# A change to a kernel

A Trainium2 kernel in Tile. Each change is traced through the code before it is run; then its result is given, and at the end why.

## The inputs

From the reference program:

~~~python
kernel_name = 'mk_adj_resnorm_d2_adj_256_610800'
def setup_inputs(seed: int = 0):
    np.random.seed(seed)
    _w = jnp.asarray
    def _rec_inputs():
        import jax
        import jax.numpy as jnp
        _gk = jax.random.key(seed)
        x = -0.0005207 + 1.001 * jax.random.normal(jax.random.fold_in(_gk, 1), (8, 2048, 256), jnp.float32)
        _a = jax.random.bernoulli(jax.random.fold_in(_gk, 2), 0.0078125, (2048, 2048))
        _a = jnp.logical_or(_a, jnp.swapaxes(_a, -1, -2))
        _a = jnp.logical_or(_a, jnp.eye(2048, dtype=bool))
        adj = _a.astype(jnp.int32)
        return x, adj
    x, adj = _rec_inputs()
    def _L0_gnn_setup():
        import jax, jax.numpy as jnp
        import numpy as np
        import math
        CHUNK = 256
        NUM_HEADS = 4
        EPS = 1e-05
        key = jax.random.key(seed)
        ks = jax.random.split(key, 12)
        B, N, F = (4, 2048, 256)
        x = jax.random.normal(ks[0], (B, N, F), dtype=jnp.float32)
        adj_matrix = jax.random.randint(ks[1], (N, N), 0, 2, dtype=jnp.int32)
        s = 1.0 / math.sqrt(F)
        Wq = jax.random.normal(ks[2], (F, F), dtype=jnp.float32) * s
        bq = jnp.zeros((F,), dtype=jnp.float32)
        Wk = jax.random.normal(ks[3], (F, F), dtype=jnp.float32) * s
        bk = jnp.zeros((F,), dtype=jnp.float32)
        Wv = jax.random.normal(ks[4], (F, F), dtype=jnp.float32) * s
        bv = jnp.zeros((F,), dtype=jnp.float32)
        Wo = jax.random.normal(ks[5], (F, F), dtype=jnp.float32) * s
        bo = jnp.zeros((F,), dtype=jnp.float32)
        gamma = jnp.ones((F,), dtype=jnp.float32)
        beta = jnp.zeros((F,), dtype=jnp.float32)
        return {'x': x, 'adj_matrix': adj_matrix, 'Wq': Wq, 'bq': bq, 'Wk': Wk, 'bk': bk, 'Wv': Wv, 'bv': bv, 'Wo': Wo, 'bo': bo, 'gamma': gamma, 'beta': beta}
    _L0_gnn_all = _L0_gnn_setup()
    _L0_gnn_in = {k: v for k, v in _L0_gnn_all.items() if k in ('Wq', 'bq', 'Wk', 'bk', 'Wv', 'bv', 'Wo', 'bo', 'gamma', 'beta', )}
    del _L0_gnn_all
    def _L1_gnn_setup():
        import jax, jax.numpy as jnp
        import numpy as np
        B, N, IN_F = (8, 1024, 256)
        N_H, D_F = (4, 64)
        NEG_SLOPE = 0.2
        key = jax.random.key(seed)
        k1, k2, k3, k4 = jax.random.split(key, 4)
        h = jax.random.normal(k1, (B, N, IN_F), dtype=jnp.float32)
        adj = jax.random.randint(k2, (N, N), 0, 2, dtype=jnp.int32)
        W = jax.random.normal(k3, (IN_F, N_H * D_F), dtype=jnp.float32) * IN_F ** (-0.5)
        a = jax.random.normal(k4, (N_H, 2 * D_F), dtype=jnp.float32) * D_F ** (-0.5)
        return {'h': h, 'adj': adj, 'W': W, 'a': a}
    _L1_gnn_all = _L1_gnn_setup()
    _L1_gnn_in = {k: v for k, v in _L1_gnn_all.items() if k in ('W', 'a', )}
    del _L1_gnn_all
    return {
        "x": x,
        "adj": adj,
        "L0_gnn_Wq": _L0_gnn_in["Wq"],
        "L0_gnn_bq": _L0_gnn_in["bq"],
        "L0_gnn_Wk": _L0_gnn_in["Wk"],
        "L0_gnn_bk": _L0_gnn_in["bk"],
        "L0_gnn_Wv": _L0_gnn_in["Wv"],
        "L0_gnn_bv": _L0_gnn_in["bv"],
        "L0_gnn_Wo": _L0_gnn_in["Wo"],
        "L0_gnn_bo": _L0_gnn_in["bo"],
        "L0_gnn_gamma": _L0_gnn_in["gamma"],
        "L0_gnn_beta": _L0_gnn_in["beta"],
        "L1_gnn_W": _L1_gnn_in["W"],
        "L1_gnn_a": _L1_gnn_in["a"],
    }
~~~

## The kernel

This version passes the check below. Parts that the changes do not touch are left out, as marked.

~~~python
from contextlib import ExitStack
import concourse.bass as bass
import concourse.tile as tile
from concourse import mybir
from concourse.masks import make_identity
from concourse._compat import with_exitstack
F32 = mybir.dt.float32
BF16 = mybir.dt.bfloat16
I32 = mybir.dt.int32
I8 = mybir.dt.int8
U8 = mybir.dt.uint8
AF = mybir.ActivationFunctionType
ALU = mybir.AluOpType
AX = mybir.AxisListType
P = 128
CH = 512
# ... lines 17 to 36 left out
):
    nc = tc.nc
    B, N, F = x.shape
    H, D = a_src.shape
    NT = N // P
    NCH = N // CH
    KC = F // P
    HP = H // 2
    D1 = D + 1
    EPS = 1e-5
    SLOPE = 0.2
    CHUNK = 256
    NK = N // CHUNK
    KT = CHUNK // P
    QT = CH // P
# ... lines 52 to 54 left out
    assert D == 64 and KC == HP and 2 * D == P and sum(BANKS) == NT
    SQ = 32
    QS = HP * NK
    SLOTS = NCH * QS
    UNITS = [(m, h) for m in range(len(BANKS)) for h in range(H)]
# ... lines 60 to 81 stand in the diff
                mybir.EngineType.PE,
                mybir.EngineType.Activation,
                mybir.EngineType.DVE,
                mybir.EngineType.Pool,
                mybir.EngineType.SP,
            }
# ... lines 88 to 96 stand in the diff
    vaug = big.tile([P, NT, H, D1], F32, tag="vaug", name="vaug")
    clipD = [tc.dram_tile([P, NT, CH], I8, name=f"clipD{q}") for q in range(NCH)]
    edgeD = [tc.dram_tile([P, NT, n * P], U8, name=f"edgeD{m}") for m, n in enumerate(BANKS)]
    rowD = tc.dram_tile([B, H, N], F32, name="rowD")
    x1D = tc.dram_tile([B, N, F], F32, name="x1D")
    ctxD = tc.dram_tile([B, N, F], F32, name="ctxD")
# ... lines 103 to 106 left out
    def weights(ap, name):
        t = consts.tile([P, KC, F], F32, tag=name, name=name)
        nc.scalar.dma_start(out=t, in_=ap.rearrange("(c p) f -> p c f", p=P))
        return t
    def column(ap, name):
        t = consts.tile([P, KC], F32, tag=name, name=name)
        nc.scalar.dma_start(out=t, in_=ap.rearrange("(c p) -> p c", p=P))
        return t
    def row(ap, name):
        t = consts.tile([P, F], F32, tag=name, name=name)
# ... lines 117 to 121 left out
    wq_sb = weights(wqT, "wq_sb")
    bq_sb = column(bq, "bq_sb")
# ... lines 124 to 128 left out
    w1_sb = consts.tile([P, KC, F + 2 * H], F32, tag="w1_sb", name="w1_sb")
    nc.scalar.dma_start(out=w1_sb[:, :, :F], in_=w1.rearrange("(c p) f -> p c f", p=P))
    nhalf = consts.tile([P, QT], F32, tag="nhalf", name="nhalf")
    nc.gpsimd.memset(nhalf, -0.5)
    nc.gpsimd.memset(vaug[:, :, :, D:D1], 1.0)
    aa = []
    for a in (a_src, a_dst):
        a_sb = small.tile([P, F], F32, tag="acc", name="a_sb")
        nc.scalar.dma_start(out=a_sb, in_=a.rearrange("h d -> (h d)").partition_broadcast(P))
        aa.append(a_sb)
    def finish_constants():
        for k, a_sb in enumerate(aa):
            for c in range(KC):
                wa = small.tile([P, F], F32, tag="ee", name="wa")
                nc.vector.tensor_mul(wa, w1_sb[:, c, :F], a_sb)
                nc.vector.tensor_reduce(
                    w1_sb[:, c, F + k * H : F + (k + 1) * H],
                    wa.rearrange("p (h d) -> p h d", h=H),
# ... lines 147 to 153 stand in the diff
                lhsT=bv_sb[:, c : c + 1].to_broadcast([P, P]),
                rhs=wo_sb[:, c, :],
                start=(c == 0),
                stop=(c == KC - 1),
            )
        nc.vector.scalar_tensor_tensor(
# ... lines 160 to 165 stand in the diff
            outgoing.pop(0)()
    class Masks:
        def __init__(self):
            self.pieces = [
                (QT * q + u, m) for q in range(NCH) for m in range(len(BANKS)) for u in range(QT)
            ]
            self.raw, self.bits, self.done = [], [], []
            self.next = 0
        def step(self):
            send()
            if self.next < len(self.pieces):
                t, m = self.pieces[self.next]
                n, j0 = BANKS[m], FIRST[m]
                araw = ep.tile([P, WIDE * P], I32, tag="e", name="araw")
                nc.sync.dma_start(
                    out=araw[:, : n * P], in_=adj[t * P : (t + 1) * P, j0 * P : (j0 + n) * P]
                )
                self.raw.append((t, m, araw))
                self.next += 1
            if self.bits:
                t, m, ab = self.bits.pop(0)
                self.turn(t, m, ab)
            if len(self.raw) > 2 or (self.raw and self.next == len(self.pieces)):
                t, m, araw = self.raw.pop(0)
                w = BANKS[m] * P
                ab = small.tile([P, WIDE * P], BF16, tag="hh", name="ab")
                nc.vector.tensor_scalar(ab[:, :w], araw[:, :w], 0, None, ALU.not_equal)
                self.bits.append((t, m, ab))
        def left(self):
# ... lines 195 to 201 stand in the diff
            nc.vector.tensor_scalar(clip[:, :n], pm[:, :n], 2 * CLIP, -CLIP, ALU.mult, ALU.add)
            edge = small.tile([P, WIDE, P], U8, tag="hp", name="edge")
            nc.scalar.copy(edge[:, :n], pm[:, :n])
            q, u = t // QT, t % QT
            mi = max(k for k in range(len(BANKS)) if FIRST[k] <= t)
            at = (t - FIRST[mi]) * P
            def stores():
                nc.sync.dma_start(
                    out=clipD[q][:, j0 : j0 + n, u * P : (u + 1) * P], in_=clip[:, :n]
                )
                nc.sync.dma_start(out=edgeD[mi][:, j0 : j0 + n, at : at + P], in_=edge[:, :n])
            outgoing.append(stores)
    def by_node(dram, b, g):
        return dram[b, g * CH : (g + 1) * CH, :].rearrange("(t p) f -> p t f", p=P)
    def load_x(b, g, name):
        t = blocks.tile([P, QT, F], F32, tag="xb", name=name)
        nc.sync.dma_start(out=t, in_=by_node(x, b, g))
        return t
    def load_squares(dst, src):
        for c in range(src.shape[1] // P):
# ... lines 222 to 228 left out
        t = blocks.tile([P, KC, CH], F32, tag="xb", name=name)
        load_squares(t, dram[b, g * CH : (g + 1) * CH, :])
        return t
    def turned(t, name):
        dst = blocks.tile([P, KC, CH], F32, tag="xT", name=name)
        nc.vector.transpose(dst.rearrange("p c n -> p (c n)"), t.rearrange("p c n -> p (c n)"))
        return dst
    def transposed(src, name, copy=nc.scalar.copy):
        dst = blocks.tile([P, KC, CH], F32, tag="xT", name=name)
        pt = two_banks([P, KC, CH], "pt")
        for c in range(KC):
            for k in range(QT):
                nc.tensor.transpose(
                    pt[:, c, k * P : (k + 1) * P], src[:, k, c * P : (c + 1) * P], identf
                )
        copy(dst, pt)
        return dst
    def project(b, g):
        cols = slice(g * CH, (g + 1) * CH)
        st = {}
        def load():
            st["x"] = load_turned(x, b, g, "xp") if b else load_x(b, g, "xp")
        def turn():
            if b:
# ... lines 253 to 268 stand in the diff
                        stop=(kc == KC - 1),
# ... lines 270 to 276 stand in the diff
            for u in range(QT):
                for kc in range(KC):
                    nc.tensor.matmul(
                        pv[:, u, :],
                        lhsT=st["xT"][:, kc, u * P : (u + 1) * P],
                        rhs=wv_sb[:, kc, :],
                        start=(kc == 0),
                        stop=(kc == KC - 1),
                    )
            nc.scalar.copy(
                vaug[:, QT * g : QT * (g + 1), :, :D],
                pv.rearrange("p t (h d) -> p t h d", h=H),
            )
        return [
            load,
# ... lines 292 to 298 stand in the diff
    def load_slab(s):
        q, hp, c = where[s]
# ... lines 301 to 309 stand in the diff
            t = KT * c + u
            ps = two_banks([P, 2, CH], "ps")
            for k in range(2):
                rows = slice(k * D, (k + 1) * D)
                nc.tensor.matmul(
                    ps[:, k, :],
                    lhsT=kT[rows, hp, t * P : (t + 1) * P],
                    rhs=qT[rows, hp, cols],
                    start=True,
# ... lines 319 to 324 stand in the diff
            nc.vector.scalar_tensor_tensor(
                pr,
                pss[u],
                -CLIP,
                slab[:, u, :].unsqueeze(1).to_broadcast([P, 2, CH]),
# ... lines 330 to 332 left out
            probs[s].append(pr)
    def exps(s, u):
        pr = probs[s][u]
        nc.scalar.activation(pr, pr, AF.Exp, scale=0.125)
    def product(s, k, alone):
        q, hp, c = where[s]
        if k == 0:
            raws[s] = small.tile([P, 2, QT, D1], F32, tag="raw", name="raw")
        pool, tag = (psL, "psL") if alone and k else (psC, "psC")
        pc = pool.tile([P, QT, D1], F32, tag=tag, name="pc")
        for i in range(QT):
            for u in range(KT):
                for z in range(2):
                    nc.tensor.matmul(
                        pc[z * D : (z + 1) * D, i, :],
                        lhsT=probs[s][u][:, k, i * P + z * D : i * P + (z + 1) * D],
                        rhs=vaug[:, KT * c + u, 2 * hp + k, :],
                        start=(u == 0),
                        stop=(u == KT - 1),
                    )
        nc.scalar.copy(raws[s][:, k], pc)
    def normalize(s):
        q, hp, c = where[s]
        raw = raws.pop(s)
        del probs[s]
        rd = small.tile([P, 2, QT, 1], F32, tag="rd", name="rd")
        nc.vector.reciprocal(rd, raw[:, :, :, D:D1])
        if c == 0:
            accs[q, hp] = small.tile([P, QT, 2, D], F32, tag="acc", name="acc")
        accv = accs[q, hp].rearrange("p t k d -> p k t d")
        part = accv
        if c:
            part = small.tile([P, 2, QT, D], F32, tag="part", name="part", bufs=1)
        nc.gpsimd.tensor_mul(part, raw[:, :, :, :D], rd.to_broadcast([P, 2, QT, D]))
        if c:
            nc.gpsimd.tensor_add(accv, accv, part)
    sums = {}
    def send_context(b, q, hp):
        acc = accs.pop((q, hp))
        cols = slice(hp * P, (hp + 1) * P)
        nc.scalar.dma_start(
            out=by_node(ctxD, b, q)[:, :, cols], in_=acc.rearrange("p t k d -> p t (k d)")
        )
    def load_context(b, q, hp):
        t = small.tile([P, 1, CH], F32, tag="ctx", name="ctx", bufs=1)
        load_squares(t, ctxD[b, q * CH : (q + 1) * CH, hp * P : (hp + 1) * P])
        sums[q, hp] = t
    def turn_context(q, hp):
# ... lines 381 to 387 stand in the diff
            )
        nc.scalar.copy(qT[:, hp, q * CH : (q + 1) * CH], pt)
    class Norm:
        def __init__(self, src, name):
            self.src, self.name = src, name
            self.mv = small.tile([P, QT, 2], F32, tag="mv", name="mv_" + name)
        def stats(self, ks):
            sts = []
            for k in ks:
                st = small.tile([P, 6], F32, tag="st", name="st_" + self.name, bufs=4)
                nc.vector.bn_stats(st, self.src[:, k, :])
                sts.append(st)
            for k, st in zip(ks, sts):
                nc.vector.bn_aggr(self.mv[:, k, :], st)
            if ks[-1] == QT - 1:
                self.rs = small.tile([P, QT], F32, tag="rs", name="rs_" + self.name)
                self.off = small.tile([P, QT], F32, tag="off", name="off_" + self.name)
                nc.vector.tensor_scalar(self.rs, self.mv[:, :, 1], EPS, None, ALU.add)
                nc.vector.tensor_scalar(self.off, self.mv[:, :, 0], -1.0, None, ALU.mult)
                nc.gpsimd.tensor_tensor(self.rs, self.rs, nhalf, ALU.pow)
                nc.gpsimd.tensor_mul(self.off, self.off, self.rs)
        def apply(self, dst):
            for k in range(QT):
                nc.scalar.activation(
                    dst[:, k, :],
                    self.src[:, k, :],
                    AF.Identity,
                    bias=self.off[:, k : k + 1],
                    scale=self.rs[:, k : k + 1],
                )
    class Between:
# ... lines 419 to 425 stand in the diff
        def shift(self):
            row = beta_sb.unsqueeze(1).to_broadcast([P, QT, F])
            nc.vector.tensor_add(self.r, self.r, row)
        def output(self, us):
            n = len(us)
# ... lines 431 to 437 stand in the diff
                    nc.tensor.matmul(
                        po[:, k, :],
                        lhsT=qT[:, c, t * P : (t + 1) * P],
                        rhs=wo_sb[:, c, :],
                        start=(c == 0),
                        stop=(c == KC - 1),
                    )
            self.po = po
        def add(self, us):
            here = slice(us[0], us[0] + len(us))
            nc.vector.tensor_add(self.y[:, here, :], self.po, self.r[:, here, :])
            if us[0] == 0:
                self.a = Norm(self.y, "a")
        def scale(self):
            row = gamma_sb.unsqueeze(1).to_broadcast([P, QT, F])
# ... lines 453 to 456 left out
        def finish(self):
            self.b2.apply(self.y)
            nc.scalar.dma_start(out=by_node(x1D, self.b, self.g), in_=self.y)
        def load(self):
            self.t = load_turned(x1D, self.b, self.g, "x1t")
        def turn(self):
            self.x1T = turned(self.t, "x1T")
        def turn_all(self):
            self.x1T = transposed(self.y, "x1T")
# ... lines 466 to 472 stand in the diff
                for c in range(KC):
                    nc.tensor.matmul(
                        pw[:, k, : F + 2 * H],
                        lhsT=self.x1T[:, c, u * P : (u + 1) * P],
                        rhs=w1_sb[:, c, :],
                        start=(c == 0),
                        stop=(c == KC - 1),
                    )
            nc.scalar.copy(
                self.waug[:, t : t + n, :, :D],
                pw[:, :, :F].rearrange("p k (h d) -> p k h d", h=H),
            )
# ... lines 485 to 513 stand in the diff
        topb = top.unsqueeze(2).to_broadcast([P, H, NT])
        ed = small.tile([P, H, NT], F32, tag="ed", name="ed", bufs=1)
        gd = small.tile([P, H, NT], F32, tag="gd", name="gd")
# ... lines 517 to 528 stand in the diff
                rhs=identf[:H, :H],
                start=True,
                stop=True,
            )
            nc.vector.tensor_copy(top, pb[:, :H])
            nc.vector.tensor_add(s, s, topb)
            nc.vector.tensor_scalar(s, s, FAR, None, ALU.min)
            nc.scalar.activation(s, s, AF.Exp, scale=1.0 - SLOPE)
            nc.vector.tensor_sub(d, d, topb)
            nc.vector.tensor_scalar(d, d, -FAR, None, ALU.max)
# ... lines 539 to 545 stand in the diff
            nc.scalar.dma_start(out=rowD[b].rearrange("h (t p) -> (h t) p", p=P), in_=flat)
            nc.gpsimd.tensor_copy(waug[:, :, :, D], ed.rearrange("p h t -> p t h"))
            for h in range(H):
                nc.gpsimd.tensor_mul(
                    waug[:, :, h, :D],
                    waug[:, :, h, :D],
                    ed[:, h, :].unsqueeze(2).to_broadcast([P, NT, D]),
                )
        return gd, [most, spread, rows]
    class Layer1:
        def __init__(self, b, gd, waug):
# ... lines 557 to 559 left out
            self.tail = []
# ... lines 561 to 563 left out
        def load_row(self, n):
            if n < len(UNITS):
                m, h = UNITS[n]
                srow = small.tile([P, WIDE * P], F32, tag="srow", name="srow")
# ... lines 568 to 572 left out
        def load_edge(self, k):
            n, jg = k // (NT // JG), k % (NT // JG)
            if n < len(UNITS):
                m, _ = UNITS[n]
# ... lines 577 to 582 left out
        def make(self):
# ... lines 584 to 604 left out
        def use(self):
            k = self.used
            n, j = k // NT, k % NT
            m, h = UNITS[n]
            if j == 0:
                self.pa = psL.tile([P, CH], F32, tag="psL", name="pa")
            e = self.e.pop(k)
            for i in range(BANKS[m]):
                for z in range(2):
                    nc.tensor.matmul(
                        self.pa[z * D : (z + 1) * D, i * D1 : (i + 1) * D1],
                        lhsT=e[:, i * P + z * D : i * P + (z + 1) * D],
                        rhs=self.waug[:, j, h, :],
                        start=(j == 0 and i == 0),
                        stop=(j == NT - 1 and i == BANKS[m] - 1),
                        skip_group_check=True,
                    )
# ... lines 622 to 627 stand in the diff
                    self.tail.pop(0)
# ... lines 629 to 647 stand in the diff
                ee,
                1.0,
                hp,
# ... lines 651 to 656 stand in the diff
                self.make()
                self.use()
    class Close:
        def __init__(self, b, g):
            self.b, self.g = b, g
            self.h = h1[:, QT * g : QT * (g + 1), :]
            self.x = blocks.tile([P, QT, F], F32, tag="xb", name="x1g")
            nc.sync.dma_start(out=self.x, in_=by_node(x1D, b, g))
        def add(self):
# ... lines 666 to 674 stand in the diff
        def do(self, s, beside=True, behind=True):
            for g, step in self.table.get(s, ()):
                if step == "load" and behind:
                    self.of[g] = Close(self.b, g)
                elif step == "finish" and behind:
                    self.of[g].finish()
                elif step == "add" and beside:
                    self.of[g].add()
                elif step == "stats" and beside:
                    self.of[g].n.stats((0, 1, 2, 3))
    masks = Masks()
    groups = [project(0, g) for g in range(NCH)]
    groups[0][0]()
    groups[1][0]()
    for _ in range(2):
        masks.step()
    groups[0][1]()
    for g in range(NCH):
        _, _, keys, values, queries = groups[g]
        keys()
        masks.step()
        values()
        masks.step()
        if g + 1 < NCH:
            groups[g + 1][1]()
        if g + 2 < NCH:
            groups[g + 2][0]()
        queries()
        masks.step()
        if g == 1:
            finish_constants()
    CLOSING = {
        -1: [(0, "load")],
        0: [(0, "add"), (1, "load")],
        1: [(0, "stats")],
        2: [(0, "finish")],
        3: [(1, "add"), (2, "load")],
        4: [(1, "stats")],
        5: [(1, "finish")],
        7: [(2, "add"), (3, "load")],
        8: [(2, "stats")],
        10: [(2, "finish")],
        11: [(3, "add")],
        12: [(3, "stats")],
        13: [(3, "finish")],
    }
    CLOSING_ALONE = {
        -1: [(0, "load"), (1, "load")],
        1: [(0, "add")],
        2: [(0, "stats"), (1, "add")],
        3: [(1, "stats")],
        4: [(0, "finish"), (2, "load")],
        5: [(1, "finish"), (3, "load")],
        7: [(2, "add")],
        8: [(2, "stats"), (3, "add")],
        9: [(3, "stats")],
        10: [(2, "finish")],
        11: [(3, "finish")],
    }
    ENDING = {
        25: [(0, "load")],
        28: [(0, "add")],
        29: [(0, "stats")],
        31: [(0, "finish")],
        46: [(1, "load")],
        49: [(1, "add")],
        50: [(1, "stats")],
        52: [(1, "finish")],
        SLOTS - 1: [(2, "load"), (3, "load")],
        SLOTS: [(2, "add"), (2, "stats"), (3, "add"), (3, "stats"), (2, "finish"), (3, "finish")],
    }
    lower = None
    for b in range(B):
# ... lines 748 to 825 stand in the diff
        def ctx():
            context(NCH - 1, 1)
        steps = [
            lambda: group.bias(),
            lambda: group.output(every),
            lambda: group.add(every),
            lambda: (group.shift(), group.a.stats(every)),
            lambda: group.a.apply(group.y),
            lambda: (group.scale(), group.again(), group.b2.stats(every)),
            lambda: group.finish(),
            lambda: group.turn_all(),
            lambda: group.values((0, 1)),
            lambda: group.values((2, 3)),
        ]
# ... lines 840 to 858 stand in the diff
            piece()
        send()
        lower = Layer1(b, gd, waug)
    closing, ending = Closing(B - 2, CLOSING_ALONE), Closing(B - 1, ENDING)
    closing.do(-1)
    for _ in range(STEP):
        lower.make()
    for s in range(SLOTS + 1):
        send()
        if s < SLOTS:
            lower.step()
        else:
            lower.rest(4)
        closing.do(s)
        ending.do(s)
    send()
def kernel(**inputs):
# ... lines 876 to 880 left out
    D = pick("L1_gnn_a").shape[1] // 2
# ... lines 882 to 911 left out
~~~

## The check

Each version is built for the chip and then run in the instruction-level simulator with its race detector on. The run must end, and the outputs must be finite and agree with the reference within bounds. A version can fail by a data race, a semaphore race, a deadlock, NaN or inf, wrong values, a read of memory that it has not written, or a refusal by the build. The simulator fills memory that was never written with NaN and refuses most reads of bytes that still belong to an earlier tile. Tile gives a tile its slot at its first write; tiles of one tag take their slots in the order in which the code first writes them, while other ready work may be reordered; a deadlock over slots is found when the kernel is built.

## Change 1, to the kernel above

~~~diff
--- before.py
+++ after.py
@@ -60,22 +60,23 @@
     FIRST = [sum(BANKS[:m]) for m in range(len(BANKS))]
     TILES = len(UNITS) * NT
     STEP = TILES // SLOTS
-    LATE = 14
+    LATE = 16
     WIDE = max(BANKS)
-    JG = 4
-    assert TILES == STEP * SLOTS and NT % JG == 0
+    JG = 2
+    PART = 2
+    assert TILES == STEP * SLOTS == 3 * PART * SLOTS // 2 and NT % JG == 0
+    assert LATE * STEP % NT == 0 and LATE % 2 == 0
     consts = ctx.enter_context(tc.tile_pool(name="consts", bufs=1))
     big = ctx.enter_context(tc.tile_pool(name="big", bufs=1))
-    prp = ctx.enter_context(tc.tile_pool(name="prp", bufs=4))
+    prp = ctx.enter_context(tc.tile_pool(name="prp", bufs=6))
     ep = ctx.enter_context(tc.tile_pool(name="ep", bufs=4))
     slabs = ctx.enter_context(tc.tile_pool(name="slabs", bufs=4))
-    edges = ctx.enter_context(tc.tile_pool(name="edges", bufs=3))
+    edges = ctx.enter_context(tc.tile_pool(name="edges", bufs=4))
     blocks = ctx.enter_context(tc.tile_pool(name="blocks", bufs=2))
     small = ctx.enter_context(tc.tile_pool(name="small", bufs=2))
     psA = ctx.enter_context(tc.tile_pool(name="psA", bufs=1, space=bass.MemoryType.PSUM))
     psC = ctx.enter_context(tc.tile_pool(name="psC", bufs=1, space=bass.MemoryType.PSUM))
-    psL = ctx.enter_context(tc.tile_pool(name="psL", bufs=2, space=bass.MemoryType.PSUM))
-    psM = ctx.enter_context(tc.tile_pool(name="psM", bufs=1, space=bass.MemoryType.PSUM))
+    psL = ctx.enter_context(tc.tile_pool(name="psL", bufs=1, space=bass.MemoryType.PSUM))
     ctx.enter_context(
         tc.manual_schedule(
             engines={
@@ -88,9 +89,9 @@
         )
     )
     turn_of = [0]
-    def two_banks(shape, name):
-        turn_of[0] ^= 1
-        return psA.tile(shape, F32, tag=f"psA{turn_of[0]}", name=name)
+    def two_banks(shape, name, dtype=F32):
+        turn_of[0] = (turn_of[0] + 1) % 3
+        return psA.tile(shape, dtype, tag=f"psA{turn_of[0]}", name=name)
     qT = big.tile([P, KC, N], F32, tag="qT", name="qT")
     kT = big.tile([P, KC, N], F32, tag="kT", name="kT")
     h1 = big.tile([P, NT, F], F32, tag="h1", name="h1")
@@ -147,7 +148,7 @@
                     AX.X,
                     ALU.add,
                 )
-        pb0 = psM.tile([P, CH], F32, tag="psM", name="pb0")
+        pb0 = two_banks([P, CH], "pb0")
         for c in range(KC):
             nc.tensor.matmul(
                 pb0[:, :F],
@@ -160,6 +161,7 @@
             bo_sb, pb0[:, :F], float(NK), bo_sb, op0=ALU.mult, op1=ALU.add
         )
         nc.vector.tensor_sub(beta_sb, beta_sb, bo_sb)
+    every = tuple(range(QT))
     outgoing = []
     def send():
         while outgoing:
@@ -195,7 +197,7 @@
             return self.next < len(self.pieces) or self.raw or self.bits
         def turn(self, t, m, ab):
             n, j0 = BANKS[m], FIRST[m]
-            pm = psL.tile([P, WIDE, P], BF16, tag="psL", name="pm")
+            pm = two_banks([P, WIDE, P], "pm", BF16)
             for k in range(n):
                 nc.tensor.transpose(pm[:, k, :], ab[:, k * P : (k + 1) * P], identb)
             clip = small.tile([P, WIDE, P], I8, tag="ee", name="clip")
@@ -253,16 +255,12 @@
                 st["xT"] = turned(st["x"], "xT")
             else:
                 st["xT"] = transposed(st["x"], "xT", nc.vector.tensor_copy)
-        def linear(dst, w, bias, apart=False):
-            if apart:
-                pps = [psL.tile([P, CH], F32, tag="psL", name="pp") for _ in range(KC)]
-            else:
-                pp = two_banks([P, KC, CH], "pp")
-                pps = [pp[:, c, :] for c in range(KC)]
+        def linear(dst, w, bias):
+            pp = two_banks([P, KC, CH], "pp")
             for c in range(KC):
                 for kc in range(KC):
                     nc.tensor.matmul(
-                        pps[c],
+                        pp[:, c, :],
                         lhsT=w[:, kc, c * P : (c + 1) * P],
                         rhs=st["xT"][:, kc, :],
                         start=(kc == 0),
@@ -270,7 +268,7 @@
                     )
             for c in range(KC):
                 nc.scalar.activation(
-                    dst[:, c, cols], pps[c], AF.Identity, bias=bias[:, c : c + 1]
+                    dst[:, c, cols], pp[:, c, :], AF.Identity, bias=bias[:, c : c + 1]
                 )
         def values():
             pv = two_banks([P, QT, F], "pv")
@@ -292,7 +290,7 @@
             turn,
             lambda: linear(kT, wk_sb, bk_sb),
             values,
-            lambda: linear(qT, wq_sb, bq_sb, b > 0 and g == NCH - 1),
+            lambda: linear(qT, wq_sb, bq_sb),
         ]
     where = [(s // QS, s % QS // NK, s % NK) for s in range(SLOTS)]
     slab_of, probs, raws, accs = {}, {}, {}, {}
@@ -301,9 +299,9 @@
         slab = slabs.tile([P, KT, CH], I8, tag="slab", name="slab")
         nc.sync.dma_start(out=slab, in_=clipD[q][:, KT * c : KT * (c + 1), :])
         slab_of[s] = slab
+    scored = {}
     def scores(s):
         q, hp, c = where[s]
-        slab = slab_of.pop(s)
         cols = slice(q * CH, (q + 1) * CH)
         pss = []
         for u in range(KT):
@@ -319,6 +317,9 @@
                     stop=True,
                 )
             pss.append(ps)
+        scored[s] = pss
+    def clip(s):
+        pss, slab = scored.pop(s), slab_of.pop(s)
         probs[s] = []
         for u in range(KT):
             pr = prp.tile([P, 2, CH], F32, tag="pr", name="pr")
@@ -381,7 +382,7 @@
         nc.vector.transpose(qT[:, hp, q * CH : (q + 1) * CH], sums.pop((q, hp))[:, 0, :])
     def context(q, hp):
         acc = accs.pop((q, hp))
-        pt = psM.tile([P, CH], F32, tag="psM", name="pt")
+        pt = two_banks([P, CH], "pt")
         for i in range(QT):
             nc.tensor.transpose(
                 pt[:, i * P : (i + 1) * P], acc[:, i].rearrange("p k d -> p (k d)"), identf
@@ -419,7 +420,7 @@
         def __init__(self, b, g, sd, waug):
             self.b, self.g, self.sd, self.waug = b, g, sd, waug
             self.r = load_x(b, g, "xg")
-            self.y = blocks.tile([P, QT, F], F32, tag="y", name="y")
+            self.y = blocks.tile([P, QT, F], F32, tag="y", name="y", bufs=1)
         def bias(self):
             row = bo_sb.unsqueeze(1).to_broadcast([P, QT, F])
             nc.vector.tensor_add(self.r, self.r, row)
@@ -431,7 +432,7 @@
             if n == QT:
                 po = two_banks([P, QT, F], "po")
             else:
-                po = psM.tile([P, 2, F], F32, tag="psM", name="po")
+                po = two_banks([P, 2, F], "po")
             for k, u in enumerate(us):
                 t = QT * self.g + u
                 for c in range(KC):
@@ -466,7 +467,7 @@
         def values(self, us):
             n, t = len(us), QT * self.g + us[0]
             if n == 1:
-                pw = psM.tile([P, 1, CH], F32, tag="psM", name="pw")
+                pw = two_banks([P, 1, CH], "pw")
             else:
                 pw = two_banks([P, 2, CH], "pw")
             for k, u in enumerate(us):
@@ -485,29 +486,24 @@
             nc.scalar.copy(
                 self.sd[:, :, t : t + n], pw[:, :, F : F + 2 * H].rearrange("p k x -> p x k")
             )
-    AHEAD = {12: lambda o: o.load()}
+    FIRST_OF = {4: lambda o: o.add(every)}
     BESIDE = {
         1: [lambda o: o.bias()],
-        4: [lambda o: o.add((0, 1))],
-        5: [lambda o: o.add((2, 3)), lambda o: o.a.stats((0, 1))],
+        5: [lambda o: o.a.stats((0, 1))],
         6: [lambda o: o.a.stats((2, 3)), lambda o: o.shift()],
         8: [lambda o: o.scale()],
         9: [lambda o: o.again(), lambda o: o.b2.stats((0, 1))],
         10: [lambda o: o.b2.stats((2, 3))],
-        14: [lambda o: o.turn()],
+        15: [lambda o: o.turn()],
     }
     BEHIND = {
-        3: lambda o: o.output((0, 1)),
-        4: lambda o: o.output((2, 3)),
+        3: lambda o: o.output(every),
         7: lambda o: o.a.apply(o.y),
         11: lambda o: o.finish(),
-        14: lambda o: o.values((0,)),
-        15: lambda o: o.values((1,)),
+        13: lambda o: o.load(),
+        15: lambda o: o.values((0, 1)),
     }
-    BESIDE_0 = {i: steps for i, steps in BESIDE.items() if i != 14} | {15: BESIDE[14]}
-    BEHIND_0 = {i: step for i, step in BEHIND.items() if i != 14} | {15: BEHIND[14]}
-    AFTER_0 = {i: lambda o, i=i: o.values((i + 1,)) for i in range(3)}
-    AFTER = {0: lambda o: o.values((2,)), 1: lambda o: o.values((3,))}
+    AFTER = {1: lambda o: o.values((2, 3))}
     def factors(b, sd, waug):
         s, d = sd[:, :H, :], sd[:, H:, :]
         top = small.tile([P, H], F32, tag="top", name="top")
@@ -517,12 +513,12 @@
         st = {}
         def most():
             nc.vector.tensor_reduce(top, d, AX.X, ALU.max)
-            pt = psM.tile([P, CH], F32, tag="psM", name="pt")
+            pt = two_banks([P, CH], "pt")
             nc.tensor.transpose(pt[:H, :P], top, identf)
             st["most"] = small.tile([H, 1], F32, tag="most", name="most")
             nc.vector.tensor_reduce(st["most"], pt[:H, :P], AX.X, ALU.max)
         def spread():
-            pb = psM.tile([P, CH], F32, tag="psM", name="pb")
+            pb = two_banks([P, CH], "pb")
             nc.tensor.matmul(
                 pb[:, :H],
                 lhsT=st["most"].to_broadcast([H, P]),
@@ -539,7 +535,7 @@
             nc.scalar.activation(ed, d, AF.Exp)
             nc.scalar.activation(gd, d, AF.Exp, scale=SLOPE - 1.0)
         def rows():
-            pr = psM.tile([P, CH], F32, tag="psM", name="pr1")
+            pr = two_banks([P, CH], "pr1")
             nc.tensor.transpose(pr[: H * NT, :P], s.rearrange("p h t -> p (h t)"), identf)
             flat = small.tile([H * NT, P], F32, tag="flat", name="flat", bufs=1)
             nc.scalar.copy(flat, pr[: H * NT, :P])
@@ -622,6 +618,7 @@
             self.used += 1
             if j == NT - 1:
                 self.tail.append(self.close(n, self.pa))
+                next(self.tail[-1])
         def rest(self, steps):
             for _ in range(steps):
                 if self.tail and next(self.tail[0], None) is None:
@@ -629,19 +626,20 @@
         def close(self, u, pa):
             m, h = UNITS[u]
             n = BANKS[m]
-            pav = pa[:, : n * D1].rearrange("p (k d) -> p k d", k=n)
+            hh = small.tile([P, n, D1], F32, tag="hh", name="hh")
+            nc.scalar.copy(hh, pa[:, : n * D1].rearrange("p (k d) -> p k d", k=n))
+            yield 1
             dn = small.tile([P, n, 1], F32, tag="dn", name="dn")
-            nc.vector.tensor_scalar(dn, pav[:, :, D:D1], 1e-30, None, ALU.max)
+            nc.vector.tensor_scalar(dn, hh[:, :, D:D1], 1e-30, None, ALU.max)
             nc.vector.reciprocal(dn, dn)
             yield 1
-            hh = small.tile([P, n, D], F32, tag="hh", name="hh")
             for k in range(n):
-                nc.scalar.activation(hh[:, k, :], pav[:, k, :D], AF.Copy, scale=dn[:, k, :])
+                nc.scalar.activation(hh[:, k, :D], hh[:, k, :D], AF.Copy, scale=dn[:, k, :])
             yield 1
             ee = small.tile([P, n, D], F32, tag="ee", name="ee")
-            nc.scalar.activation(ee, hh, AF.Exp)
+            nc.scalar.activation(ee, hh[:, :, :D], AF.Exp)
             hp = small.tile([P, n, D], F32, tag="hp", name="hp")
-            nc.scalar.activation(hp, hh, AF.Relu)
+            nc.scalar.activation(hp, hh[:, :, :D], AF.Relu)
             yield 1
             nc.vector.scalar_tensor_tensor(
                 h1[:, FIRST[m] : FIRST[m] + n, h * D : (h + 1) * D],
@@ -651,6 +649,15 @@
                 op0=ALU.min,
                 op1=ALU.add,
             )
+        def part(self, ahead):
+            self.rest(1)
+            for k in range(max(ahead, 1)):
+                if k < ahead:
+                    for _ in range(PART):
+                        self.make()
+                if k == 0:
+                    for _ in range(PART):
+                        self.use()
         def step(self):
             self.rest(1)
             for _ in range(STEP):
@@ -666,9 +673,10 @@
             nc.vector.tensor_add(self.h, self.h, self.x)
             self.n = Norm(self.h, "c")
         def finish(self):
-            o = blocks.tile([P, QT, F], F32, tag="y", name="o")
-            self.n.apply(o)
-            outgoing.append(lambda: nc.sync.dma_start(out=by_node(out, self.b, self.g), in_=o))
+            self.n.apply(self.x)
+            outgoing.append(
+                lambda: nc.sync.dma_start(out=by_node(out, self.b, self.g), in_=self.x)
+            )
     class Closing:
         def __init__(self, b, table):
             self.b, self.table, self.of = b, table, {}
@@ -748,78 +756,106 @@
         waug = blocks.tile([P, NT, H, D1], F32, tag="waug", name="waug")
         sd = small.tile([P, 2 * H, NT], F32, tag="sd", name="sd", bufs=1)
         if b == 0:
-            for s in range(3):
+            for s in range(4):
                 load_slab(s)
-            scores(0)
-            for u in range(KT):
-                exps(0, u)
+            for s in range(2):
+                scores(s)
+                clip(s)
+                for u in range(KT):
+                    exps(s, u)
         if lower:
-            for _ in range(STEP):
+            for _ in range(PART):
                 lower.make()
         closing = Closing(b - 2, CLOSING) if b > 1 else None
         if closing:
             closing.do(-1)
         group = None
-        beside, behind, after = (BESIDE, BEHIND, AFTER) if b else (BESIDE_0, BEHIND_0, AFTER_0)
-        for s in range(SLOTS):
+        for s in range(0, SLOTS, 2):
             q, hp, c = where[s]
             i = s % QS
+            more = s + 2 < SLOTS
+            alone = not lower or (b + 1 == B and s >= SLOTS - LATE)
             send()
-            if s + 3 < SLOTS:
-                load_slab(s + 3)
+            for k in (4, 5):
+                if s + k < SLOTS:
+                    load_slab(s + k)
             if i == 0:
                 before = group
                 group = Between(b, q - 1, sd, waug) if q else None
+            if s == SLOTS - 4 and b + 1 < B:
+                turns = [project(b + 1, g) for g in range(NCH)]
+                turns[0].pop(0)()
+            if s:
+                normalize(s - 1)
+            if group and i in FIRST_OF:
+                FIRST_OF[i](group)
+            def others(s):
+                i = s % QS
+                if i == 3 and q:
+                    turn_context(q - 1, 1)
+                if i == QS // 2 + 3:
+                    turn_context(q, 0)
+                if group:
+                    for step in BESIDE.get(i, ()):
+                        step(group)
+                elif closing:
+                    closing.do(s, behind=False)
+            def layer1(ahead):
+                if not lower:
+                    if ahead and masks.left():
+                        masks.step()
+                elif not alone:
+                    lower.part(ahead)
+            if more:
+                scores(s + 2)
+                scores(s + 3)
+                clip(s + 2)
+            elif b + 1 < B:
+                turns[0].pop(0)()
+            others(s)
+            product(s, 0, alone)
+            if more:
+                for u in range(KT):
+                    exps(s + 2, u)
+            layer1(2)
+            product(s, 1, alone)
+            if i == 0 and q:
+                send_context(b, q - 1, 1)
+            if i == QS // 2:
+                send_context(b, q, 0)
+            if not lower:
+                normalize(s)
+                if more:
+                    clip(s + 3)
+                others(s + 1)
+            layer1(0)
+            if lower:
+                normalize(s)
+                if more:
+                    clip(s + 3)
+                others(s + 1)
+            product(s + 1, 0, alone)
+            if more:
+                for u in range(KT):
+                    exps(s + 3, u)
+            layer1(1)
+            product(s + 1, 1, alone)
+            for i in (i, i + 1):
+                if before and i in AFTER:
+                    AFTER[i](before)
+                if group and i in BEHIND:
+                    BEHIND[i](group)
+                elif closing and not q:
+                    closing.do(s - s % QS + i, beside=False)
             if i == 1 and q:
                 load_context(b, q - 1, 1)
             if i == QS // 2 + 1:
                 load_context(b, q, 0)
-            if group and i in AHEAD:
-                AHEAD[i](group)
-            if s == SLOTS - 3 and b + 1 < B:
-                turns = [project(b + 1, g) for g in range(NCH)]
-                turns[0].pop(0)()
-            if s:
-                normalize(s - 1)
-            if s + 1 < SLOTS:
-                scores(s + 1)
-            if s == SLOTS - 1 and b + 1 < B:
-                turns[0].pop(0)()
-            if i == 3 and q:
-                turn_context(q - 1, 1)
-            if i == QS // 2 + 3:
-                turn_context(q, 0)
-            if group:
-                for step in beside.get(i, ()):
-                    step(group)
-            elif closing:
-                closing.do(s, behind=False)
-            product(s, 0, not lower)
-            if s + 1 < SLOTS:
-                for u in range(KT):
-                    exps(s + 1, u)
-            if lower:
-                if b + 1 < B or s < SLOTS - LATE:
-                    lower.step()
-            elif masks.left():
-                masks.step()
-            product(s, 1, not lower)
-            if before and i in after:
-                after[i](before)
-            if i == 0 and q:
-                send_context(b, q - 1, 1)
-            if i == QS // 2:
-                send_context(b, q, 0)
-            if group and i in behind:
-                behind[i](group)
-            elif closing and not q:
-                closing.do(s, beside=False)
         normalize(SLOTS - 1)
         send()
         before = group
         gd, fs = factors(b, sd, waug)
         group = None
-        every = tuple(range(QT))
         def begin():
             nonlocal group
             group = Between(b, NCH - 1, sd, waug)
@@ -840,19 +876,19 @@
         if b + 1 < B:
             (k0, v0, q0), (l1, t1, k1, v1, q1), (l2, t2, k2, v2, q2), (l3, t3, k3, v3, q3) = turns
             rest = [lambda: lower.rest(1)] if lower else []
-            first = [] if b else [lambda: before.values((1,))]
-            order = [begin, *rest, l1, *rest, *first, lambda: before.values((2, 3))]
-            order += [*rest, ctx, *rest, k0]
+            order = [begin, *rest, l1, *rest, lambda: before.values((2, 3)), *rest, ctx, *rest, k0]
             order += [steps[0], t1, steps[1], v0, steps[2], steps[3], l2, k1, steps[4], q0]
             order += [steps[5], v1, t2, l3, steps[6], q1, steps[7], k2, steps[8], steps[9], t3, v2]
-            order += [lambda: [load_slab(s) for s in range(3)], fs[0], q2, fs[1], k3, fs[2], v3]
-            order += [lambda: scores(0), q3, lambda: [exps(0, u) for u in range(KT)]]
+            order += [lambda: [load_slab(s) for s in range(4)], fs[0], q2, fs[1], k3, fs[2], v3]
+            order += [lambda: scores(0), lambda: clip(0), q3]
+            order += [lambda: [exps(0, u) for u in range(KT)], lambda: scores(1), lambda: clip(1)]
+            order += [lambda: [exps(1, u) for u in range(KT)]]
         else:
             step = lower.step
             order = [begin, lambda: before.values((2, 3)), steps[0], step, ctx, step, steps[1], step]
             order += [steps[2], step, steps[3], step, steps[4], step, steps[5], step, steps[6], step]
             order += [steps[7], step, steps[8], step, steps[9], step, fs[0], step, fs[1], step, fs[2]]
-            order += [step, lambda: lower.rest(4)]
+            order += [step, step, step, lambda: lower.rest(4)]
             assert sum(p is step for p in order) == LATE
         for piece in order:
             send()
~~~

### Trace

1. Hunks in order.
 - Constants: LATE 14→16, JG 4→2, PART=2, new asserts. Pools: prp 4→6, edges 3→4, psL 2→1 slot, psM removed.
 - `two_banks` rotates over three tags psA0..2 and takes a dtype.
 - `pb0`, `pm`, `pp`, `pt`, `po`, `pw`, `pb`, `pr1` move to `two_banks`; `apart` goes.
 - `scores` splits into `scores` and `clip`, with `scored` between them.
 - Between.y gets bufs=1; the BESIDE/BEHIND/AFTER tables change.
 - Layer1: `close` first copies pa to `hh`; `part` is added; Close.finish writes in place into self.x.
 - The main loop goes by slot pairs; `order` lists change.

2. PSUM banks. psA holds three tags, one slot each, of [P,2,512] F32 = 4 KiB = 2 banks: 6 banks. psC `pc` is QT·D1 = 4·65 = 260 fp32 = 1040 B: 1 bank. psL is 1 bank. The total is 8, which is the 8 banks per partition of the Trainium skill's PSUM page. `pm` is [P,WIDE,P] BF16; n·D1 ≤ 512 fp32 limits BANKS to 7, so pm is at most 1792 B and fits.

3. Asserts. N=2048, NT=16, NCH=4, HP=2, NK=8, QS=16, SLOTS=64. TILES = len(BANKS)·4·16. `3*PART*SLOTS//2` = 192, so len(BANKS)=3 and STEP=3; BANKS sums to 16 over three, WIDE at least 6. LATE·STEP = 48 = 3·16. `LATE % 2` holds. NT % JG holds. The counted `step` entries in the last order decide the LATE assert: after begin/values/steps[0] come step, ctx, step, steps[1], step (3); line 2: after steps[2],[3],[4],[5],[6] five more (8); line 3: after steps[7],[8],[9] three, after fs[0], fs[1] two (13); last line three (16). It equals LATE.

4. Layer1 tile counts. `part(2)` makes 4 and uses 2; `part(0)` uses 2 because max(0,1)=1 and k==0; `part(1)` makes 2 and uses 2. Per pair: 6 made, 6 used, as 3·2. For a full batch 32 pairs give 192 made plus PART=2 made before. Does that exceed TILES? `make` is left out partly; the old code made STEP ahead and then called make on every step, so make must stop at the end by itself: old total 3+192 also exceeded 192. Does `use` stop likewise? Used is 192 exactly. In the last batch s < 48: 24 pairs, 144 used, then 16 `step`s of STEP=3 give 48: 192. Does unit closing match? 144 = 9·16, so the pending `pa` is between units when `alone` begins.

5. E-tile slots. ep has 4 slots under tag "e". Made ahead 2; part(2) order: k=0 makes 2 (4 live), uses 2 (2 live), k=1 makes 2 (4 live). part(0) uses 2 (2 live), part(1) makes 2 (4), uses 2 (2). The peak is 4, equal to the slots. In the last phase `step` runs make, use three times with 2 ahead: peak 3. The Closing end makes STEP=3 and then step: make gives 4, use 3: peak 4. `araw` shares tag "e" in masks, only when `lower` is None; `raw` holds at most 3. Do masks end before Layer1 begins? left() loops cover that: pieces are 16·3=48; steps before the loop are 2+12=14; in batch 0 `layer1` calls masks.step when `ahead` is nonzero: twice per pair, 64 in all. A piece at step p is compared at about p+2 and turned one later, so 48 pieces end near 52 steps, 38 into the loop, thus 19 pairs.

6. Do the masks arrive before the slabs that read them? Pieces go in order q, m, u, so q=0 is 12 pieces, q=1 24, q=2 36, q=3 48. A piece pushed on step p is compared on step p+2 (raw exceeds 2 when the third is there) and turned on step p+3, with stores queued and sent on the next send. For q=0, piece index 11 enters on step 12 and is turned on step 15. Only 14 steps ran before the loop (2 + 3·4). Yet `load_slab(s)` for s=0..3 in b==0 reads clipD[0][:, 2c:2c+2, :], that is j tiles 0..7 with all four u.
 With the piece order m before u, slab c needs j tiles 2c, 2c+1, m banks with FIRST ≤ j: slabs 0..3 need j 0..7, in m=0 and m=1 (BANKS at most 7, at least 2). Piece index 7 is m=1,u=3: step 8, turned on 11, sent on 12. Slabs 0..3 are thus covered if FIRST[2] > 7, that is BANKS[0]+BANKS[1] ≥ 8, true as the third is at most 7 (≥9).
 Loop s=0 loads slabs 4,5: j 8..11. FIRST[2] ≥ 9, so m=2, pieces 8..11, may be needed: pieces 8,9,10 are turned on steps 12,13,14; piece 11 on step 15.

7. What runs first at s=0: `send()` then `load_slab(4)`, `load_slab(5)`, before any masks.step of the loop. Slab 5 needs j=10,11. If BANKS[0]+BANKS[1] ≥ 12, m≤1 covers them; with (6,5,5) FIRST[2]=11 and j=11 belongs to m=2, u=3 not yet stored: a read of unwritten DRAM. BANKS itself is left out (lines 52 to 54). The exact timing of step must be checked: step 1 appends piece0 (raw 1); step 2 raw 2; step 3 raw 3 >2, pop piece0 → bits; step 4 turns piece0. So piece p enters on step p+1 and is turned on p+4: piece 11 on 15, piece 10 on 14. After 14 steps piece 11 is missing; piece 10's store is sent by the loop's `send()`.

8. How did the old code stand? Old: slabs 0..2 before; s=0 loads slab 3, s=1 loads slab 4 after one more step (15), s=2 slab 5. Old piece 11 was turned at s=0 and sent at s=1. So the old schedule was safe for any BANKS, and the new one loads 4 and 5 a pair earlier. Slab 4 needs j=8,9; slab 5 j=10,11. Safety needs FIRST[2] ≥ 12, as BANKS (6,6,4) or (7,7,2), (7,5,4) gives; (6,5,5), (5,6,5) and (5,5,6) give 10 or 11.
 Bounds: `edge` is DRAM [P,NT,n·P] and `h * D` use any split. `self.pa` [P,512] admits 7·65=455. `ab` of WIDE·P and `araw` cost space with WIDE, so 6 is likely. The line that decides is left out; a possible fault.

9. Later q boundaries in batch 0. At s, slabs s+4 and s+5 are loaded with 14+s masks steps done and sent (2 per pair). q=1 slab 16 is loaded at s=12: steps 26, turned pieces up to 22. Slab 16,17 need j 0..3, m=0, pieces 12..15: ready. s=16 loads slabs 20,21 (j 8..11): steps 30, turned through 26: all q=1 (12..23). q=2 slab 32 at s=28: steps 42, through 38, needs ≤35. Only the first group is tight.

10. `scores` and PSUM turns. In the pair: scores(s+2) takes two turns (A,B), scores(s+3) takes C and then A again; that last needs clip(s+2) u=0 to release A, and clip(s+2) is written after scores(s+3). TensorE waits for the first clip on VectorE; VectorE's clip(s+2) depends on A's matmul, earlier on PE. The wait is not circular so long as the release of A is known: does Tile, with first writes in tag order, wait for a reader that the code issues later? The tile `ps` of scores(s+2), u=0 is read by `pss[u]` in clip(s+2), later in program order; the first write of the fourth ps would precede it in program order. Releases depend on all accessors, and the scheduler orders by a heap with slot waits; the matmul into A simply is not ready until clip has been scheduled. Under `manual_schedule` with all five engines named, however, each engine's order is as written; PE order is scores(s+3) u=1, after which come product matmuls; DVE order is clip(s+2). No cycle: clip(s+2) needs pr from prp (6 slots).

11. prp slots. Live at the pair's start: probs s (2) and s+1 (2). clip(s+2) takes 2: six. clip(s+3) takes 2 more, and needs the release of probs[s] by product(s,1), issued before clip(s+3) in every branch. The product's PE reads sit behind scores(s+3) u=1, which waits only on clip(s+2) u=0. That closes. Slabs: 4 slots; at s live are s+2,s+3 and loads s+4,s+5: their slots are those of s, s+1, already clipped.

12. Other two_banks turns between scores and clip(s+3): `others(s)` takes no PSUM tile, `masks.step` → `pm` through two_banks in layer1(2). `pm` takes B next. Then layer1(0) does no mask. clip(s+3) then precedes layer1(1), whose pm takes C: free. `FIRST_OF` add at i=4 reads po written by output(every) at i=3 of the prior pair. po took one turn X, and the next pair's first ps take Y, Z, X-after-add: the add is issued before scores, so it closes.

13. BEHIND steps: i in (i, i+1) handles i=2,3 → output(every) after both products, qT block context 0 and 1: `turn_context(q-1,1)` in others(3), which precedes. load_context at i==1 was rewritten `i` after the for loop: `for i in (i, i+1)` leaves i at the odd value, so `i == 1` and `i == QS//2+1` are reached, each in its own pair. send_context tests i even before that. The closure `others(s)` has its own i. accs[q-1,1] gets its last normalize at the start of pair i=0, before send. For q,0: i=8, normalize(s-1) before. load_context 'ctx' reads ctxD after send: ordered.

14. `AFTER[1]` values((2,3)) needs before.x1T; BESIDE 15 turn, BEHIND 13 load after finish at 11 of x1D. The blocks y tag is bufs=1: before.y ends at finish's store (i=11), next y first written at i=4 next q. In the tail, begin makes the next Between; its y is written in add. group.turn_all reads y before the next batch. Closes.

15. psL with one slot: `pa` is freed by the hh copy that `next(self.tail[-1])` issues at once. Alone mode uses psL for k=1 only when pa is between units (144 = 9·16). In the first batch lower is None. `hh` is [P,n,D1] shared with `ab`, 2 slots; close n's four remaining stages precede the next unit, 16 uses. `nc.scalar.activation(hh..., hh...)` is elementwise in place. Close.finish: n.apply(self.x) overwrites x after add read it; blocks "xb" has 2 slots, and the out DMA holds the slot. CLOSING keeps one live Close plus the next: 2 slots, with "xg" and "xb" of Between also there only for q≥1; closing "load" (3) at s=7, finish(3) at 13, before q=1 at 16 loads xg. ENDING 25 load 0 is the final loop with CLOSING_ALONE done by 11. In CLOSING: load 1 at 0, finish 0 at 2, load 2 at 3. CLOSING at s=2 finish and 3 load are both in behind order, and `outgoing` is sent at s=4, after load(2) at 3: the code's order is finish(0) queued, Close(2) allocates a third xb and issues its SP load, and only then the out store on the same SP queue.

16. That is a slot cycle. Slots: Close 0 in slot 0, Close 1 in slot 1, both live (1 added at s=3 in others, x then dropped only after finish(1) at 5). Close(2) load needs slot 0, released after out store 0. The store is a lambda popped by `send()` at s=4. The load DMA stands earlier on nc.sync. Does any send come between? `closing.do(2, beside=False)` then `closing.do(3, beside=False)` run in the same `for i in (i, i+1)` loop, with no send between. With SP ordered as written, the load waits for a store behind it on the same queue: a deadlock that the build finds. In the old code s=3's own `send()` lay between, and x was freed at add anyway. The b>1 closing runs in batch 2 at s=2.

17. Ranking. The cycle of step 16 rests on printed lines: `manual_schedule` names SP, blocks has bufs=2, and "xb" is shared. If SP were free to reorder, first writes of xb keep code order and the store could go ahead; the left-out lines 75 to 87 show all five engine types in the set. The DRAM early read of step 7 depends on BANKS and would be met only when run. The build comes first, so the forecast is a deadlock over the xb slots at Close(2).

Verdict before the run: it deadlocks (chance of passing: 15 in 100).

### Result

The version deadlocked.

~~~text
DeadlockException: Deadlock detected!
Tile x1g_12729 (needed by I-12730, InstDMACopy from kernel.py::671) is waiting for a slot of tag 'xb' of pool 'blocks' (bufs=2); all of that tag's slots are held by x1g_12298, x1g_12517.
Tile ps_12981 (needed by I-12982, InstMatmult from kernel.py::312) is waiting for a slot of tag 'psA0' of pool 'psA' (bufs=1); all of that tag's slots are held by ps_12972.
If the tiles on a line above must be live at the same time, raise bufs= for their tag or give some of them another tag.
  line 944, in kernel: with tile.TileContext(nc) as tc:
~~~

## Trying a fix

Step 16 found it: x1g_12729 is Close(2)'s load in `blocks` tag `xb`, and x1g_12298 and x1g_12517 are Closes 0 and 1. ps_12981, likely two pairs later, waits for a clip whose slab load queues behind it. `CLOSING_ALONE` repeats the slip at 4 and 5.

~~~diff
--- before.py
+++ after.py
@@ -717,6 +717,6 @@
         1: [(0, "stats")],
         2: [(0, "finish")],
-        3: [(1, "add"), (2, "load")],
-        4: [(1, "stats")],
+        3: [(1, "add")],
+        4: [(1, "stats"), (2, "load")],
         5: [(1, "finish")],
         7: [(2, "add"), (3, "load")],
@@ -732,6 +732,7 @@
         2: [(0, "stats"), (1, "add")],
         3: [(1, "stats")],
-        4: [(0, "finish"), (2, "load")],
-        5: [(1, "finish"), (3, "load")],
+        4: [(0, "finish")],
+        5: [(1, "finish"), (2, "load")],
+        6: [(3, "load")],
         7: [(2, "add")],
         8: [(2, "stats"), (3, "add")],
~~~

Each moved load now follows a `send()` that issues the store of the Close whose slot it takes: pair 4 in `CLOSING`, slots 5 and 6 in `CLOSING_ALONE`. The adds at 7 and 8 still come later, and no space is added. The remaining risk is the early clipD read of step 7, which depends on the left-out BANKS, and a second slot fault further on. Both keep the odds moderate. Chance of passing: 57 in 100.

The patched version read memory that it had not written, or went out of bounds.

~~~text
RuntimeError: Attempt to read data for DRAM tensor clipD0_96 accessed memory that's partially uninitialized
~~~

### A second try, on top of the first

The first try cured the `xb` deadlock, and the fault it hid now shows. The message names clipD0 and no instruction; the read is likely the one of step 7. Fourteen `masks.step()` calls run before the loop, piece p is turned on call p+4, so piece 11 needs fifteen. The change has pair 0 load slabs 4 and 5, tiles 8 to 11, before its first mask step, while the old loop loaded slab 5 at slot 2. If BANKS puts tile 11 or an earlier one in the third bank, part of clipD0 is unwritten. A repair must turn piece 11 and queue its stores before pair 0's `send()`. One further step in the `b == 0` block does that and keeps the slab distance. Slabs 6 and 7 and the groups of step 9 have their pieces in time.

~~~diff
--- before.py
+++ after.py
@@ -758,4 +758,5 @@
         sd = small.tile([P, 2 * H, NT], F32, tag="sd", name="sd", bufs=1)
         if b == 0:
+            masks.step()
             for s in range(4):
                 load_slab(s)
~~~

The fifteenth step turns piece 11, and the `send()` that opens pair 0 issues its stores on SP before `load_slab(4)` and `load_slab(5)`. The step first sends piece 10's stores, so the two slots of `ee` and `hp` suffice, and `araw` keeps within the four slots of `e`. The `pm` turn shifts the PSUM rotation by one, which no count depends on. What remains is a fault later in the run that this read hid. Chance of passing: 74 in 100.

The patched version passed the check.

The run shows both patches together suffice; it does not isolate the hunks or print `BANKS`, so the second cause rested on left-out lines. The patches cure both faults for the check, though nothing was run on a chip. Given up: room for the moved loads to run early, and one mask step moved ahead of the loop. "A repair must turn piece 11" is too strong: loading slabs 4 and 5 later would also do.

## Why change 1 failed

A tile of tag `xb` gets its slot at its first write, and the slot frees only after the old tile's last reader. With `self.n.apply(self.x)` that reader is the store that `send()` issues. In the kernel before, `o` was a separate tile of tag `y`, so the `xb` slot was free after `add`, and each slot of the loop had its own `send()`.

The second fault has another rule: a load from DRAM gets only what stores earlier in program order have written. Ordering cannot supply a store that the code issues later. The piece stores reach `nc.sync` through `outgoing`, so they count from the next `send()`, not from the turn. Before the change the loop took one mask step in each slot and loaded three slabs ahead, which kept the stores in front of the loads.

On a chip. The build stops while the instructions are being ordered, so no program exists and nothing reaches a chip.

The trace in hindsight. Step 16 decided the deadlock, with the right pair and queue.

False steps:
- Step 15: "CLOSING keeps one live Close plus the next: 2 slots": at s=3 it needs three, as step 16 then finds. It also missed that `CLOSING_ALONE` puts `finish` and a load together at 4 and 5.
- Step 8: "loads 4 and 5 a pair earlier": slab 4 moves one slot (s=1 to s=0), slab 5 two.
- Step 8: "`edge` is DRAM": the DRAM tiles are `edgeD`; `edge` is a tile of `small`. Nothing in the forecast rests on it.
- Step 17: "left-out lines 75 to 87 show all five engine types": those names are printed.

Steps 7 and 8 named the early read of clipD as a possible fault that hangs on the left-out `BANKS`. The first try's run then read clipD0 where it was partly unwritten, and the patched version passes with one more mask step, which bears that reading out.

To carry over. When a change writes a result in place into a loaded tile and defers its store, check in every schedule table that a `send()` stands between `finish` and the load that takes over the slot of the finished tile, especially where the loop now takes two slots per `send()`. Where it also loads further ahead, count, for each load, the producer steps whose stores are sent before it; the first loads have the least room here.
